# A change to a kernel

A Trainium2 kernel in raw Bass. Each change is traced through the code before it is run; then its result is given, and at the end why.

## The inputs

From the reference program:

~~~python
kernel_name = 'mk_seq_preln_d1_jaxref_r4_cf9b87'
~~~

The reference program's inputs, by name, type and shape:

~~~text
L0_attn_input_tensor: float32 [4, 1024, 256]
L0_attn_ln_gamma: float32 [256]
L0_attn_ln_beta: float32 [256]
L0_attn_W_in: float32 [256, 1160]
L0_attn_b_in: float32 [1160]
L0_attn_A_log: float32 [8]
L0_attn_D_skip: float32 [8]
L0_attn_dt_bias: float32 [8]
L0_attn_W_out: float32 [512, 256]
L0_attn_b_out: float32 [256]
L0_ffn_Wr: float32 [8, 256]
L0_ffn_br: float32 [8]
L0_ffn_Wl1: float32 [8, 256, 1024]
L0_ffn_bl1: float32 [8, 1024]
L0_ffn_Wl2: float32 [8, 512, 256]
L0_ffn_bl2: float32 [8, 256]
L0_ffn_biases_N: float32 [8]
~~~

## The kernel

This version passes the check below. Parts that the changes do not touch are left out, as marked.

~~~python
from contextlib import ExitStack
import concourse.bass as bass
from concourse import mybir
ALU = mybir.AluOpType
ACT = mybir.ActivationFunctionType
F32 = mybir.dt.float32
F32R = mybir.dt.float32r
BF16 = mybir.dt.bfloat16
I32 = mybir.dt.int32
U32 = mybir.dt.uint32
AX_X = mybir.AxisListType.X
P = 128
D = 256
# ... lines 14 to 20 left out
BATCH, SEQ = 4, 1024
TOKENS = BATCH * SEQ
CHUNKS = TOKENS // P
CPS = SEQ // P
GC = 4
GT_ = GC * P
EPS = 1e-5
NE = 8
# ... lines 29 to 36 left out
GROUP_PRODUCTS = ["u0", "u1", "bd", "cb", "cum", "z0", "z1", "z2", "z3"]
RING = len(GROUP_PRODUCTS)
class Steps:
    def __init__(self, eng, sem, base=0, per_round=0, r=0):
        self.eng, self.sem, self.base, self.per_round, self.r, self.n = eng, sem, base, per_round, r, 0
    def did(self, ins):
        self.n += 1
        ins.then_inc(self.sem, 1)
        return self.n
    def wait(self, n=None):
        n = self.n if n is None else n
        self.eng.wait_ge(self.sem, self.per_round * self.r + (self.base + n) if self.per_round else self.base + n)
    def link(self, ins):
        self.wait(self.did(ins))
# ... lines 51 to 80 left out
def mamba(nc, ctx, consts, scores, xf_dram, x, win, wout, gam, bet, bz, bcb, bx, bdt, alog, dskip, dtb, bout,
# ... lines 82 to 102 left out
    x1, u0 = sb("x1", [P, GC, D]), sb("u0", [P, GC, D])
    st = sb("st", [P, GC, 6])
    mv1, mv2 = sb("mv1", [P, GC, 2]), sb("mv2", [P, GC, 2])
    ve1, ve2, rs1, rs2 = (sb(n, [P, GC]) for n in ("ve1", "ve2", "rs1", "rs2"))
# ... lines 107 to 124 left out
    st3, mv3, ve3, rs3 = sb("st3", [P, 6]), sb("mv3", [P, 2]), sb("ve3", [P, 1]), sb("rs3", [P, 1])
    pa = [bank("pa0"), bank("pa1")]
    ps = [bank("ps0"), bank("ps1")]
    px, pg, py, po = bank("px"), bank("pg"), bank("py"), bank("po")
# ... lines 129 to 134 left out
    ut_ready, uh_ready, ul_ready, ah_ready, gt_ready, gh_ready = (
        sem(n) for n in ("ut_ready", "uh_ready", "ul_ready", "ah_ready", "gt_ready", "gh_ready"))
    x_in, xp_stored, xf_stored = ([sem(f"{n}{k}") for k in range(2)] for n in ("x_in", "xp_stored", "xf_stored"))
    stats1, rstd1, x1_ready, xr_ready, stats2, rstd2, u0_ready = (
        sem(n) for n in ("stats1", "rstd1", "x1_ready", "xr_ready", "stats2", "rstd2", "u0_ready"))
    a_full, a_free, bd_ready, sp_ready, a_ready, sil_ready = (
        sem(n) for n in ("a_full", "a_free", "bd_ready", "sp_ready", "a_ready", "sil_ready"))
    segr_ready, seg_full, l_ready, g_full, gm_ready, m_ready = (
        sem(n) for n in ("segr_ready", "seg_full", "l_ready", "g_full", "gm_ready", "m_ready"))
    x_full, xs_ready, dtx_ready, wx_ready, dxs_ready = (
        sem(n) for n in ("x_full", "xs_ready", "dtx_ready", "wx_ready", "dxs_ready"))
    n_full, st_ready, yi_full, ye_full, y_ready, yt_full, gate_ready, o_full, xp_ready = (
        sem(n) for n in ("n_full", "st_ready", "yi_full", "ye_full", "y_ready", "yt_full", "gate_ready", "o_full",
                         "xp_ready"))
    stats3, rstd3, xf_ready, xft_full, xft_ready, sc_full, sc_ready = (
        sem(n) for n in ("stats3", "rstd3", "xf_ready", "xft_full", "xft_ready", "sc_full", "sc_ready"))
    dve_did, act_did, pool_did = sem("dve_did"), sem("act_did"), sem("pool_did")
    xg_dram = x.rearrange("(g c p) d -> g p c d", p=P, c=GC)
    zero_rows = out[TOKENS:TOKENS + P, :]
    NLOADS = 13
    def par(c):
        return c % 2
    def gpar(c):
        return (c // GC) % 2, c % GC
    def cnt(s, c):
# ... lines 160 to 165 stand in the diff
        def load_x(g_dram, half_):
            sp.dma_start(xi[:, half_], g_dram).then_inc(x_in[half_], 16)
        def row(a):
            return a.partition_broadcast(P)
        load_x(xg_dram[0], 0)
        for dst, src in ((gams[:], gam), (bets[:], bet), (win_raw, win), (bzs[:], bz), (bcbs[:], bcb),
                         (bdts[:], row(bdt[0])), (dtbs[:], row(dtb[0])), (bxs[:], row(bx[0])),
                         (alogs[:], row(alog[0])), (dsk[:], row(dskip[0])), (bouts[:], row(bout[0])),
                         (wrs[:], wr), (wout_raw, wout)):
            sp.dma_start(dst, src).then_inc(c_load, 16)
        load_x(xg_dram[1], 1)
        sp.wait_ge(cleared, 1)
        sp.dma_start(zero_rows, wx[:, 0, 0:D]).then_inc(c_const, 16)
        def body(s, last):
            for c in range(CPS + 2):
                if c % GC == 0 and c < CPS and not last:
                    g = c // GC
                    sp.wait_ge(xr_ready, gcnt(s, g))
                    load_x(xg_dram[bass.ds(2 * s + (g + 2), 1)].rearrange("a p c d -> (a p) c d"), g)
                if 1 <= c <= CPS:
                    n = c - 1
                    sp.wait_ge(xp_ready, cnt(s, n))
                    sp.dma_start(out[bass.ds(s * SEQ + n * P, P), :], xp[:, par(n)]) \
                        .then_inc(xp_stored[par(n)], 16)
                    sp.wait_ge(xf_ready, cnt(s, n))
                    sp.dma_start(xf_dram[bass.ds(s * SEQ + n * P, P), :], xf[:, par(n)]) \
                        .then_inc(xf_stored[par(n)], 16)
        with sp.Fori(0, BATCH - 1) as s:
            body(s, False)
        body(BATCH - 1, True)
# ... lines 196 to 200 left out
    def _(pool):
        steps0 = Steps(pool, masks)
# ... lines 203 to 206 left out
        for t, op, base, mult, step, fill in ((ident, ALU.not_equal, 0, 1, -1, 1.0), (le, ALU.is_ge, 0, -1, 1, 0.0),
                                              (gt, ALU.is_gt, 0, 1, -1, 0.0), (lt, ALU.is_gt, 0, -1, 1, 0.0)):
            steps0.did(pool.affine_select(out=t[:], in_=t[:], compare_op=op, fill=fill, base=base,
                                          pattern=[[step, P]], channel_multiplier=mult))
        steps0.wait()
        def rstd(dst, src, n, ready, value, done):
            pool.wait_ge(ready, value)
            pool.tensor_tensor(dst, src, half[:, 0:n], ALU.pow).then_inc(done, 1)
        def residual(s, g, steps, a, b):
            h = g % 2
            pool.wait_ge(x1_ready, gcnt(s, g))
            steps.link(pool.tensor_tensor(xr[:, h, a:b], xi[:, h, a:b], x1[:, a:b], ALU.add))
            ins = pool.tensor_tensor(xr[:, h, a:b], xr[:, h, a:b],
                                     bouts[:].unsqueeze(1).to_broadcast([P, b - a, D]), ALU.add)
            if b == GC:
                ins.then_inc(xr_ready, 1)
        def segment(s, n):
            h, k = gpar(n)
            pool.wait_ge(a_ready, gcnt(s, n // GC))
            if n:
                pool.wait_ge(seg_full, cnt(s, n - 1))
            for part in range(2):
                ins = pool.tensor_tensor(segr[part][:], le[:].unsqueeze(1).to_broadcast([P, HEADS, P]),
                                         aap[part][:, h, k].bitcast(F32).unsqueeze(2).to_broadcast([P, HEADS, P]),
                                         ALU.mult)
            ins.then_inc(segr_ready, 1)
        def heads(t):
            return t.rearrange("p (h d) -> p h d", h=HEADS)
        def per_head(t):
            return t.unsqueeze(2).to_broadcast([P, HEADS, HD])
        def scaled(s, n):
            h, k = gpar(n)
            pool.wait_ge(xs_ready, cnt(s, n))
            pool.tensor_tensor(heads(dtx[:, par(n)]), heads(xs[:, par(n)]), per_head(dt[:, h, k]), ALU.mult) \
                .then_inc(dtx_ready, 1)
            pool.tensor_tensor(heads(dxs[:, par(n)]), heads(xs[:, par(n)]), per_head(dsk[:]), ALU.mult) \
                .then_inc(dxs_ready, 1)
            pool.wait_ge(a_free, gcnt(s, n // GC - 1, RING) + (GROUP_PRODUCTS.index("cum") + 3))
            pool.wait_ge(dtx_ready, cnt(s, n))
            pool.tensor_tensor(heads(wx[:, par(n)]), heads(dtx[:, par(n)]), per_head(ex[:, h, 1, k]), ALU.mult) \
                .then_inc(wx_ready, 1)
        POOL_LINKS = 4
        steps = Steps(pool, pool_did)
        rstd(rs1[:], ve1[:], GC, stats1, 1, rstd1)
        pool.wait_ge(c_load, 16 * NLOADS)
# ... lines 252 to 281 stand in the diff
        act.sem_inc(xft_ready, 1)
        act.sem_inc(sc_ready, 1)
        for k in range(2):
            act.sem_inc(xp_stored[k], 16)
            act.sem_inc(xf_stored[k], 16)
        act.wait_ge(c_load, 16 * NLOADS)
        act.mul(bzh[:], bzs[:], 0.5).then_inc(act_did, 1)
        act.activation(nega[:], alogs[:], ACT.Exp).then_inc(nega_ready, 1)
        act.wait_ge(act_did, 1)
        act.activation(winp[0][:], win_raw, ACT.Identity).then_inc(high_ready, 1)
        act.activation(woutp[0][:], wout_raw, ACT.Identity).then_inc(high_ready, 1)
        act.wait_ge(masks, 10)
        act.activation(gtr[:], gt[:], ACT.Identity).then_inc(high_ready, 1)
        def group(s, g, parts):
            h = g % 2
            for k, what in enumerate(GROUP_PRODUCTS):
                if what not in parts:
                    continue
                src = pa[k % 2]
                if what != "bd":
                    act.wait_ge(a_full, gcnt(s, g - 1, RING) + (k + 1))
                if what in ("u0", "u1"):
# ... lines 304 to 308 left out
                elif what == "bd":
                    act.wait_ge(bd_ready, gcnt(s, g))
                    act.activation(spa[:], bd[:, h, :, STATE:], ACT.Abs).then_inc(act_did, 1)
                    act.activation(spr[:], bd[:, h, :, STATE:], ACT.Relu).then_inc(a_free, 1)
                    act.wait_ge(act_did, gcnt(s, g - 1, 2) + 2)
                    act.activation(spe[:], spa[:], ACT.Exp, scale=-1.0).then_inc(act_did, 1)
                    act.wait_ge(act_did, gcnt(s, g - 1, 2) + 3)
                    act.activation(spl[:], spe[:], ACT.Ln, bias=1.0).then_inc(sp_ready, 1)
                elif what == "cb":
                    act.activation(ct[:, h], src[0:STATE, :], ACT.Identity, bias=bcbs[0:STATE])
                    act.activation(bt[:, h], src[STATE:2 * STATE, :], ACT.Identity, bias=bcbs[STATE:2 * STATE]) \
                        .then_inc(a_free, 1)
                elif what == "cum":
                    act.activation(ex[:, h].rearrange("p a c n -> p (a c n)"), src[:, 0:3 * GC * HEADS], ACT.Exp) \
                        .then_inc(a_free, 1)
                else:
                    f = int(what[1])
                    act.wait_ge(sil_ready, gcnt(s, g - 1, FB) + (f + 1))
                    act.activation(zh[:, f % 2], src[:], ACT.Identity, bias=bzh[:, f:f + 1], scale=0.5)
                    act.activation(th[:, f % 2], src[:], ACT.Tanh, bias=bzh[:, f:f + 1], scale=0.5) \
                        .then_inc(a_free, 1)
        def decay(s, n):
            act.wait_ge(seg_full, cnt(s, n))
            act.activation(lm[:, par(n), 0:4], ps[0][:].rearrange("p (h i) -> p h i", h=4), ACT.Exp)
            act.activation(lm[:, par(n), 4:8], ps[1][:].rearrange("p (h i) -> p h i", h=4), ACT.Exp) \
                .then_inc(l_ready, 1)
# ... lines 335 to 368 stand in the diff
        dve.wait_ge(scratched, 1)
        dve.sem_inc(sil_ready, 2)
        dve.wait_ge(nega_ready, 1)
        dve.wait_ge(masks, 10)
        def stats(src, ve, mv, steps, done):
            n = [steps.did(dve.bn_stats(st[:, k], src[:, k])) for k in range(GC)]
            steps.wait(n[-1])
            wait_here(dve, scratch)
            for k in range(GC):
                m = steps.did(dve.bn_aggr(mv[:, k], st[:, k]))
            steps.wait(m)
            dve.tensor_scalar(ve[:], mv[:, :, 1], EPS, None, ALU.add).then_inc(done, 1)
        def normalise(dst, src, mv, rs, done):
            for k in range(GC):
                ins = dve.tensor_scalar(dst[:, k], src[:, k], mv[:, k, 0:1], rs[:, k:k + 1], ALU.subtract, ALU.mult)
            ins.then_inc(done, 1)
        def first_stats(s, g, steps):
            dve.wait_ge(x_in[g % 2], 16 * s + 16 * (g // 2 + 1))
            stats(xi[:, g % 2], ve1, mv1, steps, stats1)
        def first_norm(s, g, steps):
            dve.wait_ge(rstd1, gcnt(s, g))
            if not (isinstance(s, int) and 2 * s + g == 0):
                dve.wait_ge(xr_ready, gcnt(s, g - 1))
            normalise(x1, xi[:, g % 2], mv1, rs1, x1_ready)
            dve.wait_ge(x1_ready, gcnt(s, g))
            stats(x1, ve2, mv2, steps, stats2)
        def second_norm(s, g):
            dve.wait_ge(rstd2, gcnt(s, g))
            if not (isinstance(s, int) and 2 * s + g == 0):
                dve.wait_ge(a_full, gcnt(s, g - 2, RING) + 2)
            normalise(u0, x1, mv2, rs2, u0_ready)
        def low_u(s, g):
            for d in range(DK):
                dve.wait_ge(a_free, gcnt(s, g - 1, RING) + (d + 3))
                dve.tensor_tensor(utp[1][:, g % 2, d], ut[:, d], utp[0][:, g % 2, d].bitcast(F32), ALU.subtract) \
                    .then_inc(ul_ready, 1)
        def steps_dt(s, g, steps):
            h = g % 2
            dve.wait_ge(sp_ready, gcnt(s, g))
            steps.link(dve.tensor_tensor(dt[:, h], spr[:], spl[:], ALU.add))
            steps.link(dve.scalar_tensor_tensor(aa[:, h], dt[:, h], -1.0,
                                                nega[:].unsqueeze(1).to_broadcast([P, GC, HEADS]), ALU.mult, ALU.mult))
            steps.link(dve.tensor_copy(aap[0][:, h], aa[:, h]))
            dve.tensor_tensor(aap[1][:, h], aa[:, h], aap[0][:, h].bitcast(F32), ALU.subtract).then_inc(a_ready, 1)
        def by_token(s, g):
            n = GC * (STATE + HEADS)
            dve.wait_ge(a_full, gcnt(s, g - 1, RING) + (GROUP_PRODUCTS.index("bd") + 1))
            dve.tensor_tensor(bd[:, g % 2], pa[0][:, 0:n].rearrange("p (c n) -> p c n", c=GC),
                              bdts[:].unsqueeze(1).to_broadcast([P, GC, STATE + HEADS]), ALU.add).then_inc(bd_ready, 1)
        def silu(s, g):
            for f in range(FB):
                dve.wait_ge(a_free, gcnt(s, g - 1, RING) + (GROUP_PRODUCTS.index(f"z{f}") + 3))
                dve.scalar_tensor_tensor(sil[:, g % 2, f], th[:, f % 2], 1.0, zh[:, f % 2], ALU.add, ALU.mult) \
                    .then_inc(sil_ready, 1)
        def inner_x(s, n):
            dve.wait_ge(x_full, cnt(s, n))
            dve.tensor_tensor(xs[:, par(n)], px[:], bxs[:], ALU.add).then_inc(xs_ready, 1)
        def masked(s, n):
            dve.wait_ge(g_full, cnt(s, n))
            dve.tensor_tensor(gm[:, par(n)], pg[:, 0:P], le[:], ALU.mult).then_inc(gm_ready, 1)
        def mixing(s, n):
            dve.wait_ge(gm_ready, cnt(s, n))
            dve.wait_ge(l_ready, cnt(s, n))
            dve.tensor_tensor(lm[:, par(n)], lm[:, par(n)],
# ... lines 433 to 444 stand in the diff
            dve.tensor_tensor(new, new, pg[0:STATE, :], ALU.add).then_inc(st_ready, 1)
        def gate(s, n):
            h, k = gpar(n)
            dve.wait_ge(yt_full, cnt(s, n))
            dve.wait_ge(sil_ready, gcnt(s, n // GC, FB) + 2)
            dve.tensor_tensor(gT[:].rearrange("p (f t) -> p f t", f=FB),
                              py[:].rearrange("p (f t) -> p f t", f=FB), sil[:, h, :, k * P:(k + 1) * P], ALU.mult) \
                .then_inc(gt_ready, 1)
        def gate_low(s, n):
            dve.wait_ge(gh_ready, cnt(s, n))
            dve.wait_ge(gt_ready, cnt(s, n))
            dve.tensor_tensor(gTp[1][:, par(n)], gT[:], gTp[0][:, par(n)].bitcast(F32), ALU.subtract) \
                .then_inc(gate_ready, 1)
        def residual(s, n, steps):
            h, k = gpar(n)
            dve.wait_ge(o_full, cnt(s, n))
            dve.wait_ge(xp_stored[par(n)], s * (8 * CPS) + 16 * (n // 2 + 1))
            dve.tensor_tensor(xp[:, par(n)], po[:, 0:D], xr[:, h, k], ALU.add).then_inc(xp_ready, 1)
            dve.wait_ge(xp_ready, cnt(s, n))
            a = steps.did(dve.bn_stats(st3[:], xp[:, par(n)]))
            steps.wait(a)
            wait_here(dve, scratch)
            steps.link(dve.bn_aggr(mv3[:], st3[:]))
            dve.tensor_scalar(ve3[:], mv3[:, 1:2], EPS, None, ALU.add).then_inc(stats3, 1)
        def last_norm(s, n):
            dve.wait_ge(rstd3, cnt(s, n))
            dve.wait_ge(xf_stored[par(n)], s * (8 * CPS) + 16 * (n // 2 + 1))
            dve.tensor_scalar(xf[:, par(n)], xp[:, par(n)], mv3[:, 0:1], rs3[:], ALU.subtract, ALU.mult) \
                .then_inc(xf_ready, 1)
        def output(s, n, steps):
            h, k = gpar(n)
# ... lines 476 to 483 stand in the diff
                steps.link(dve.tensor_tensor(yy, py[:], yy, ALU.add))
                dve.tensor_tensor(yy, yy, dxs[:, par(n)], ALU.add).then_inc(y_ready, 1)
            else:
                dve.tensor_tensor(yy, py[:], dxs[:, par(n)], ALU.add).then_inc(y_ready, 1)
        steps = Steps(dve, dve_did)
        dve.wait_ge(high_ready, 2)
        dve.tensor_tensor(winp[1][:], win_raw, winp[0][:].bitcast(F32), ALU.subtract).then_inc(parts_ready, 1)
        dve.tensor_tensor(woutp[1][:], wout_raw, woutp[0][:].bitcast(F32), ALU.subtract).then_inc(parts_ready, 1)
        first_stats(0, 0, steps)
        first_norm(0, 0, steps)
        second_norm(0, 0)
        low_u(0, 0)
        dve.wait_ge(parts_ready, 2)
        steps.link(dve.tensor_tensor(bdts[:, STATE:], bdts[:, STATE:], dtbs[:], ALU.add))
        by_token(0, 0)
        steps_dt(0, 0, steps)
        silu(0, 0)
# ... lines 501 to 552 stand in the diff
        pe.wait_ge(high_ready, 3)
        pe.wait_ge(parts_ready, 2)
        def group(s, g, parts):
            h = g % 2
            for k, what in enumerate(GROUP_PRODUCTS):
                if what not in parts:
                    continue
                dst = pa[k % 2]
                pe.wait_ge(a_free, gcnt(s, g - 1, RING) + max(k + 1, 2))
                if what in ("u0", "u1"):
                    d = int(what[1])
                    pe.wait_ge(u0_ready, gcnt(s, g))
                    for c in range(GC):
                        ins = pe.transpose(dst[:, c * P:(c + 1) * P], u0[:, c, d * P:(d + 1) * P], ident[:])
                elif what == "bd":
                    pe.wait_ge(ul_ready, gcnt(s, g, 2))
                    n0 = STATE + HEADS
                    for c in range(GC):
                        for d in range(DK):
                            ins = split_matmul(pe, dst[:, c * n0:(c + 1) * n0],
                                               [u[:, h, d, c * P:(c + 1) * P] for u in utp],
                                               [w[:, d, PROJ - n0:PROJ] for w in winp], d == 0, d == DK - 1)
                elif what == "cb":
# ... lines 576 to 578 left out
                elif what == "cum":
                    pe.wait_ge(a_ready, gcnt(s, g))
# ... lines 581 to 587 left out
                        ins = split_matmul(pe, dst[:], [w[:, d, f * P:(f + 1) * P] for w in winp],
                                           [u[:, h, d] for u in utp], d == 0, d == DK - 1)
                ins.then_inc(a_full, 1)
        def inner_x(s, n):
            h, k = gpar(n)
            if n:
                pe.wait_ge(xs_ready, cnt(s, n - 1))
            for d in range(DK):
                ins = split_matmul(pe, px[:], [u[:, h, d, k * P:(k + 1) * P] for u in utp],
                                   [w[:, d, INNER:2 * INNER] for w in winp], d == 0, d == DK - 1)
            ins.then_inc(x_full, 1)
        def scores_cb(s, n):
            h, k = gpar(n)
            pe.wait_ge(segr_ready, cnt(s, n))
            if n:
                pe.wait_ge(l_ready, cnt(s, n - 1))
                pe.wait_ge(xft_ready, s * CPS + (max(n - 3, 0) + 1))
                pe.wait_ge(sc_ready, s * CPS + (max(n - 3, 0) + 1))
            for j in range(2):
                for part in (1, 0):
                    ins = pe.matmul(ps[j][:], gtr[:], segr[part][:, 4 * j:4 * j + 4].rearrange("p h i -> p (h i)"),
# ... lines 609 to 618 stand in the diff
            h, k = gpar(n)
            pe.wait_ge(wx_ready, cnt(s, n))
            pe.wait_ge(gm_ready, cnt(s, n))
            pe.matmul(pg[0:STATE, :], bd[:, h, k, 0:STATE], wx[:, par(n)], start=True, stop=True).then_inc(n_full, 1)
        def transposed(s, n):
            pe.wait_ge(y_ready, cnt(s, n))
            for f in range(FB):
                ins = pe.transpose(py[:, f * P:(f + 1) * P], y[:, par(n), f * P:(f + 1) * P], ident[:])
# ... lines 627 to 632 stand in the diff
            ins.then_inc(o_full, 1)
# ... lines 634 to 647 stand in the diff
            pe.wait_ge(l_ready, cnt(s, exps))
            pe.wait_ge(sc_ready, s * CPS + (n + 1))
            for d in range(DK):
                ins = pe.transpose(ps[0][:, d * P:(d + 1) * P], xf[:, par(n), d * P:(d + 1) * P], ident[:])
            ins.then_inc(xft_full, 1)
        def router(s, n):
            pe.wait_ge(xft_ready, s * CPS + (n + 2))
            for d in range(DK):
                ins = pe.matmul(ps[1][:, 0:NE], xft[:, par(n), d], wrs[:, d], start=d == 0, stop=d == DK - 1)
            ins.then_inc(sc_full, 1)
# ... lines 658 to 696 stand in the diff
        return ctx.enter_context(nc.sbuf_tensor(name, shape, dt))
    def sem(name):
        return ctx.enter_context(nc.semaphore(name))
    lt, ones = consts["lt"], consts["ones"]
    te = [P, CHUNKS, NE]
    brs, bns = sb("brs", [P, NE]), sb("bns", [P, NE])
    ebs, eb_rest, eb3 = sb("ebs", [P, NE * EB // P]), sb("eb_rest", [P, NE * EB // P]), \
        sb("eb3", [P, 3, NE * EB // P], BF16)
    top, wts, biased, cand = sb("top", [P, CHUNKS]), sb("wts", te), sb("biased", te), sb("cand", te)
    pick = sb("pick", [P, TOPK, CHUNKS, NE])
    order = sb("order", [P, NE])
    val = sb("val", [P, TOPK, CHUNKS])
    total = sb("total", [P, CHUNKS])
    chosen = sb("chosen", te)
    before = [sb("before0", te), sb("before1", te)]
    many, iota_k = sb("many", [P, NE, CHUNKS]), sb("iota_k", [P, CHUNKS])
    tiles = sb("tiles", [P, NE])
    upto = [sb("upto0", [P, NE]), sb("upto1", [P, NE])]
    base = sb("base", [P, NE])
    slot, slots = sb("slot", te), sb("slots", [P, TOPK, CHUNKS])
    slot_i, tile_i, row_i = (sb(n, [P, CHOICES], I32) for n in ("slot_i", "tile_i", "row_i"))
# ... lines 718 to 748 left out
    def _(pool):
        for t, pattern, start, mult in ((order[:], [[-1, NE]], NE, 0), (iota_k[:], [[P, CHUNKS]], 0, 0),
                                        (iota_r[:], [[1, P]], 0, 0), (iota_t[:], [[1, TILES]], 0, 0),
                                        (token1[:], [[0, TOPK], [P, CHUNKS]], 1, 1), (spare[:], [[0, 1]], TOKENS + 1, 1)):
            pool.iota(t, pattern=pattern, base=start, channel_multiplier=mult,
# ... lines 754 to 766 left out
    def _(dve):
        steps = Steps(dve, did)
# ... lines 769 to 824 left out
        do(dve.tensor_tensor(base[:], last_tile[:], tiles[:], ALU.subtract))
# ... lines 826 to 828 left out
        do(dve.scalar_tensor_tensor(slot[:], per_expert(base), float(P), slot[:], ALU.mult, ALU.add))
# ... lines 830 to 871 left out
def experts(nc, ctx, consts, tab, w1s, w2s, b3, xf_dram, out):
# ... lines 873 to 900 left out
    def _(pool):
# ... lines 902 to 912 left out
        def body(i, last):
# ... lines 914 to 926 left out
        body(0, False)
        with pool.Fori(1, ROUNDS - 1) as i:
            body(i, False)
        body(ROUNDS - 1, True)
        pool.wait_ge(added, 16 * TILES)
    @block.scalar
    def _(act):
# ... lines 934 to 946 left out
        def body(i, last):
            for j in range(UNROLL):
                if not last or j + 2 < UNROLL:
                    xt_copy(i, j + 2)
                if not last or j + 1 < UNROLL:
                    tanh(i, j + 1)
                ht_copy(i, j)
        with act.Fori(0, ROUNDS - 1) as i:
            body(i, False)
        body(ROUNDS - 1, True)
    @block.vector
    def _(dve):
# ... lines 959 to 975 left out
        def body(i, last, first=False):
            for j in range(UNROLL):
                if not last or j + 1 < UNROLL:
                    swiglu(i, j + 1)
                weigh(i, j)
        body(0, False)
        with dve.Fori(1, ROUNDS - 1) as i:
            body(i, False)
        body(ROUNDS - 1, True)
    @block.tensor
    def _(pe):
# ... lines 987 to 1034 left out
        def body(i, last):
            for j in range(UNROLL):
                if not last or j + 2 < UNROLL:
                    transpose_x(i, j + 2)
                more, guard = not last or j + 1 < UNROLL, not (isinstance(i, int) and i == 0 and j == 0)
                if more:
                    up(i, j + 1, 0, guard)
                transpose_h(i, j)
                if more:
                    up(i, j + 1, 1, guard)
                down(i, j)
        body(0, False)
        with pe.Fori(1, ROUNDS - 1) as i:
            body(i, False)
        body(ROUNDS - 1, True)
def kernel(**inputs):
# ... lines 1051 to 1083 left out
    return r.results[0]["out_rows"][:TOKENS].reshape(BATCH, SEQ, D)
~~~

## The check

Each version is built for the chip and then run in the instruction-level simulator with its race detector on. The run must end, and the outputs must be finite and agree with the reference within bounds. A version can fail by a data race, a semaphore race, a deadlock, NaN or inf, wrong values, a read of memory that it has not written, or a refusal by the build. The simulator fills memory that was never written with NaN and refuses most reads of bytes that still belong to an earlier tile. The race detector takes semaphore waits and drains, with what follows from them, as order. Queue order serves between TensorE's matmuls and transposes, except in the row-tile case below; on another engine it does not order a compute instruction's write after an earlier compute instruction's read, whatever the distance. It also counts as data races, when nothing orders them, two engines on one PSUM bank and 32-partition quadrant, reads included; two matmuls from different row tiles of one tiling mode into one bank and quadrant; and two Pool instructions in which different Q7 cores both read or both write the same 16 partitions, the cores being counted from each operand's start partition. A wait on an engine's compute instruction covers its earlier compute instructions. Most reads of SBUF or PSUM bytes last written under another tensor's name are refused, padding included.

## Change 1, to the kernel above

~~~diff
--- before.py
+++ after.py
@@ -160,6 +160,13 @@
         return s * CPS + (c + 1)
     def gcnt(s, g, per=1):
         return s * (2 * per) + per * (g + 1)
+    def states(s, n):
+        return s * (CPS - 1) + (n // CPS) * (CPS - 1) + (n % CPS + 1)
+    FIRST, ROUND = range(2), range(2, CPS + 2)
+    def here(n, end):
+        return 0 <= n and not (end and n >= CPS)
+    def group_here(g, end):
+        return not (end and g >= 2)
     block = ctx.enter_context(nc.Block())
     @block.sync
     def _(sp):
@@ -252,30 +259,35 @@
         residual(0, 0, steps, 0, GC)
         rstd(rs2[:], ve2[:], GC, stats2, 1, rstd2)
         segment(0, 0)
+        rstd(rs1[:], ve1[:], GC, stats1, 2, rstd1)
         pool.wait_ge(c_const, 16)
         scaled(0, 0)
-        def body(s, nxt):
-            steps = Steps(pool, pool_did, base=1, per_round=POOL_LINKS, r=s)
-            for c in range(CPS + 1):
-                ahead = c < CPS - 1 or (nxt and c == CPS - 1)
-                g = c // GC + 1
-                prepares = c < CPS and (g == 1 or nxt)
-                if ahead:
-                    segment(s, c + 1)
-                if prepares and c % GC == 1:
-                    rstd(rs2[:], ve2[:], GC, stats2, gcnt(s, g), rstd2)
-                if ahead:
-                    scaled(s, c + 1)
-                if prepares and c % GC == 0:
-                    rstd(rs1[:], ve1[:], GC, stats1, gcnt(s, g), rstd1)
-                if c:
-                    rstd(rs3[:], ve3[:], 1, stats3, cnt(s, c - 1), rstd3)
-                if prepares and c % GC in (1, 2):
-                    a = 2 * (c % GC - 1)
-                    residual(s, g, steps, a, a + 2)
+        segment(0, 1)
+        def step(s, c, end, steps):
+            k, g = c % GC, c // GC + 1
+            if here(c + 1, end):
+                scaled(s, c + 1)
+            if here(c - 1, end):
+                rstd(rs3[:], ve3[:], 1, stats3, cnt(s, c - 1), rstd3)
+            if k == 0 and group_here(g, end):
+                rstd(rs2[:], ve2[:], GC, stats2, gcnt(s, g), rstd2)
+            if here(c + 2, end):
+                segment(s, c + 2)
+            if k in (1, 2) and group_here(g, end):
+                residual(s, g, steps, 2 * (k - 1), 2 * k)
+            if k == 2 and group_here(g + 1, end):
+                rstd(rs1[:], ve1[:], GC, stats1, gcnt(s, g + 1), rstd1)
+        for c in FIRST:
+            step(0, c, False, steps)
+        base = steps.n
         with pool.Fori(0, BATCH - 1) as s:
-            body(s, True)
-        body(BATCH - 1, False)
+            steps = Steps(pool, pool_did, base=base, per_round=POOL_LINKS, r=s)
+            for c in ROUND:
+                step(s, c, False, steps)
+            assert steps.n == POOL_LINKS
+        steps = Steps(pool, pool_did, base=base, per_round=POOL_LINKS, r=BATCH - 1)
+        for c in ROUND:
+            step(BATCH - 1, c, True, steps)
     @block.scalar
     def _(act):
         act.sem_inc(a_free, 2)
@@ -335,34 +347,37 @@
         def gate_high(s, n):
             act.wait_ge(gt_ready, cnt(s, n))
             act.activation(gTp[0][:, par(n)], gT[:], ACT.Identity).then_inc(gh_ready, 1)
-        def router(s, n):
+        def turned(s, n):
             act.wait_ge(xft_full, cnt(s, n))
             act.activation(xft[:, par(n)].rearrange("p d t -> p (d t)"), ps[0][:, 0:D], ACT.Identity) \
                 .then_inc(xft_ready, 1)
+        def score(s, n):
             act.wait_ge(sc_full, cnt(s, n))
             act.activation(scores[:, bass.ds(s * CPS + n, 1)], ps[1][:, 0:NE].unsqueeze(1), ACT.Identity) \
                 .then_inc(sc_ready, 1)
         group(0, 0, GROUP_PRODUCTS)
         decay(0, 0)
-        def body(s, nxt):
-            for c in range(CPS):
-                g, k = c // GC + 1, c % GC
-                if c:
-                    gate_high(s, c - 1)
-                if c < CPS - 1 or nxt:
-                    decay(s, c + 1)
-                if k == 1 and (g == 1 or nxt):
-                    group(s, g, ["u0", "u1"])
-                if c >= 2:
-                    router(s, c - 2)
-                if g == 1 or nxt:
-                    group(s, g, STAGES[k])
-            gate_high(s, CPS - 1)
-            router(s, CPS - 2)
-            router(s, CPS - 1)
+        def step(s, c, end):
+            k, g = c % GC, c // GC + 1
+            if here(c + 1, end):
+                decay(s, c + 1)
+            if here(c, end):
+                gate_high(s, c)
+            if k == 1 and group_here(g, end):
+                group(s, g, ["u0", "u1"])
+            if here(c - 2, end):
+                turned(s, c - 2)
+            if group_here(g, end):
+                group(s, g, STAGES[k])
+            if here(c - 2, end):
+                score(s, c - 2)
+        for c in FIRST:
+            step(0, c, False)
         with act.Fori(0, BATCH - 1) as s:
-            body(s, True)
-        body(BATCH - 1, False)
+            for c in ROUND:
+                step(s, c, False)
+        for c in ROUND:
+            step(BATCH - 1, c, True)
     @block.vector
     def _(dve):
         dve.memset(scratch[:], 0.0).then_inc(scratched, 1)
@@ -433,12 +448,12 @@
                               gm[:, par(n)].unsqueeze(1).to_broadcast([P, HEADS, P]), ALU.mult).then_inc(m_ready, 1)
         def state(s, n, steps):
             h, k = gpar(n)
-            dve.wait_ge(n_full, s * (CPS - 1) + (n + 1))
-            if n == 0:
+            dve.wait_ge(n_full, states(s, n))
+            if n % CPS == 0:
                 dve.tensor_copy(hst[:, 1], pg[0:STATE, :]).then_inc(st_ready, 1)
                 return
             new = hst[:, par(n + 1)]
-            dve.wait_ge(st_ready, s * (CPS - 1) + n)
+            dve.wait_ge(st_ready, states(s, n - 1))
             steps.link(dve.tensor_tensor(new.rearrange("p (h d) -> p h d", h=HEADS),
                                          hst[:, par(n)].rearrange("p (h d) -> p h d", h=HEADS),
                                          ex[0:STATE, h, 2, k].unsqueeze(2).to_broadcast([STATE, HEADS, HD]), ALU.mult))
@@ -476,8 +491,8 @@
             dve.wait_ge(yi_full, cnt(s, n))
             dve.wait_ge(dxs_ready, cnt(s, n))
             yy = y[:, par(n)]
-            if n:
-                dve.wait_ge(ye_full, s * (CPS - 1) + n)
+            if n % CPS:
+                dve.wait_ge(ye_full, states(s, n - 1))
                 steps.link(dve.tensor_tensor(yy.rearrange("p (h d) -> p h d", h=HEADS),
                                              po[:].rearrange("p (h d) -> p h d", h=HEADS),
                                              ex[:, h, 0, k].unsqueeze(2).to_broadcast([P, HEADS, HD]), ALU.mult))
@@ -501,52 +516,51 @@
         inner_x(0, 0)
         masked(0, 0)
         mixing(0, 0)
+        first_stats(0, 1, steps)
+        def step(s, c, end, steps):
+            k, g = c % GC, c // GC + 1
+            if here(c, end):
+                output(s, c, steps)
+                if c % CPS != CPS - 1:
+                    state(s, c, steps)
+            if here(c + 1, end):
+                inner_x(s, c + 1)
+            if here(c, end):
+                gate(s, c)
+            if here(c + 1, end):
+                masked(s, c + 1)
+                mixing(s, c + 1)
+            if here(c - 1, end):
+                residual(s, c - 1, steps)
+            if here(c, end):
+                gate_low(s, c)
+            if k == 2 and group_here(g, end):
+                steps_dt(s, g, steps)
+            if k == 0 and group_here(g, end):
+                first_norm(s, g, steps)
+            if here(c - 1, end):
+                last_norm(s, c - 1)
+            if k == 2 and group_here(g + 1, end):
+                first_stats(s, g + 1, steps)
+            if k == 0 and group_here(g, end):
+                second_norm(s, g)
+            if k == 1 and group_here(g, end):
+                low_u(s, g)
+                by_token(s, g)
+            if k == 3 and group_here(g, end):
+                silu(s, g)
+        for c in FIRST:
+            step(0, c, False, steps)
         base = steps.n
-        def body(s, nxt, per_round):
-            steps = Steps(dve, dve_did, base=base, per_round=per_round, r=s)
-            for c in range(CPS):
-                ahead = c < CPS - 1 or nxt
-                g, k = c // GC + 1, c % GC
-                prepares = g == 1 or nxt
-                if c:
-                    gate(s, c - 1)
-                if c < CPS - 1:
-                    state(s, c, steps)
-                if c:
-                    gate_low(s, c - 1)
-                if prepares and k == 1:
-                    second_norm(s, g)
-                if ahead:
-                    inner_x(s, c + 1)
-                    masked(s, c + 1)
-                if prepares and k == 0:
-                    first_stats(s, g, steps)
-                if prepares and k == 2:
-                    steps_dt(s, g, steps)
-                if c:
-                    residual(s, c - 1, steps)
-                if prepares and k == 1:
-                    low_u(s, g)
-                output(s, c, steps)
-                if c:
-                    last_norm(s, c - 1)
-                if ahead:
-                    mixing(s, c + 1)
-                if prepares and k == 0:
-                    first_norm(s, g, steps)
-                if prepares and k == 1:
-                    by_token(s, g)
-                if prepares and k == 3:
-                    silu(s, g)
-            gate(s, CPS - 1)
-            gate_low(s, CPS - 1)
-            residual(s, CPS - 1, steps)
-            last_norm(s, CPS - 1)
-            return steps.n
         DVE_STEPS = 2 * (4 * GC + 3) + (CPS - 2) + 2 * CPS + 2 * (CPS - 1)
         with dve.Fori(0, BATCH - 1) as s:
-            assert body(s, True, DVE_STEPS) == DVE_STEPS
-        body(BATCH - 1, False, DVE_STEPS)
+            steps = Steps(dve, dve_did, base=base, per_round=DVE_STEPS, r=s)
+            for c in ROUND:
+                step(s, c, False, steps)
+            assert steps.n == DVE_STEPS
+        steps = Steps(dve, dve_did, base=base, per_round=DVE_STEPS, r=BATCH - 1)
+        for c in ROUND:
+            step(BATCH - 1, c, True, steps)
     @block.tensor
     def _(pe):
         pe.wait_ge(masks, 10)
@@ -609,10 +623,10 @@
                                     start=part == 1, stop=part == 0)
             ins.then_inc(seg_full, 1)
             pe.wait_ge(a_free, gcnt(s, n // GC - 1, RING) + (GROUP_PRODUCTS.index("cb") + 3))
-            if n == CPS:
+            if n % CPS:
+                pe.wait_ge(st_ready, states(s, n - 1))
+            elif n:
                 pe.wait_ge(gm_ready, cnt(s, n - 1))
-            elif n:
-                pe.wait_ge(st_ready, s * (CPS - 1) + n)
             pe.matmul(pg[:, 0:P], bt[:, h, k * P:(k + 1) * P], ct[:, h, k * P:(k + 1) * P], start=True, stop=True) \
                 .then_inc(g_full, 1)
         def new_state(s, n):
@@ -627,6 +641,8 @@
             ins.then_inc(yt_full, 1)
         def out_proj(s, n):
             pe.wait_ge(gate_ready, cnt(s, n))
+            if (n + 1) % CPS == 0:
+                pe.wait_ge(xp_ready, cnt(s, n - 1))
             for f in range(FB):
                 ins = split_matmul(pe, po[:, 0:D], [g[:, par(n), f * P:(f + 1) * P] for g in gTp],
                                    [w[:, f] for w in woutp], f == 0, f == FB - 1)
@@ -634,14 +650,17 @@
         def within(s, n):
             pe.wait_ge(m_ready, cnt(s, n))
             pe.wait_ge(dtx_ready, cnt(s, n))
+            if n:
+                pe.wait_ge(gt_ready, cnt(s, n - 1))
             for hh in range(HEADS):
                 ins = pe.matmul(py[:, hh * HD:(hh + 1) * HD], lm[:, par(n), hh], dtx[:, par(n), hh * HD:(hh + 1) * HD],
                                 start=True, stop=True)
             ins.then_inc(yi_full, 1)
         def across(s, n):
             h, k = gpar(n)
-            pe.wait_ge(st_ready, s * (CPS - 1) + n)
-            pe.wait_ge(xp_ready, cnt(s, n - 1))
+            pe.wait_ge(st_ready, states(s, n - 1))
+            if n >= 2:
+                pe.wait_ge(xp_ready, cnt(s, n - 2))
             pe.matmul(po[:], ct[:, h, k * P:(k + 1) * P], hst[:, par(n)], start=True, stop=True).then_inc(ye_full, 1)
         def turn_xf(s, n, exps):
             pe.wait_ge(xf_ready, cnt(s, n))
@@ -658,39 +677,38 @@
         group(0, 0, GROUP_PRODUCTS)
         inner_x(0, 0)
         scores_cb(0, 0)
-        def body(s, nxt):
-            for c in range(CPS):
-                ahead = c < CPS - 1 or nxt
-                if c < CPS - 1:
-                    new_state(s, c)
-                if c:
-                    transposed(s, c - 1)
-                if ahead:
-                    inner_x(s, c + 1)
-                    scores_cb(s, c + 1)
-                if c:
-                    out_proj(s, c - 1)
-                if c >= 2:
-                    turn_xf(s, c - 2, c + 1 if ahead else c)
-                within(s, c)
-                g, k = c // GC + 1, c % GC
-                if k == 1 and (g == 1 or nxt):
-                    group(s, g, ["u0", "u1"])
-                if c:
-                    across(s, c)
-                if c >= 2:
-                    router(s, c - 2)
-                if g == 1 or nxt:
-                    group(s, g, STAGES[k])
-            transposed(s, CPS - 1)
-            out_proj(s, CPS - 1)
-            turn_xf(s, CPS - 2, CPS if nxt else CPS - 1)
-            router(s, CPS - 2)
-            turn_xf(s, CPS - 1, CPS if nxt else CPS - 1)
-            router(s, CPS - 1)
+        within(0, 0)
+        def step(s, c, end):
+            k, g = c % GC, c // GC + 1
+            if here(c, end) and c % CPS != CPS - 1:
+                new_state(s, c)
+            if here(c + 1, end):
+                inner_x(s, c + 1)
+            if here(c, end):
+                transposed(s, c)
+            if here(c + 1, end):
+                scores_cb(s, c + 1)
+            if here(c - 1, end):
+                out_proj(s, c - 1)
+            if k == 1 and group_here(g, end):
+                group(s, g, ["u0", "u1"])
+            if here(c - 2, end):
+                turn_xf(s, c - 2, c + 1 if here(c + 1, end) else CPS - 1)
+            if group_here(g, end):
+                group(s, g, STAGES[k])
+            if here(c - 2, end):
+                router(s, c - 2)
+            if here(c + 1, end):
+                if (c + 1) % CPS:
+                    across(s, c + 1)
+                within(s, c + 1)
+        for c in FIRST:
+            step(0, c, False)
         with pe.Fori(0, BATCH - 1) as s:
-            body(s, True)
-        body(BATCH - 1, False)
+            for c in ROUND:
+                step(s, c, False)
+        for c in ROUND:
+            step(BATCH - 1, c, True)
 STAGES = [[], ["bd"], ["cb", "cum"], ["z0", "z1", "z2", "z3"]]
 def route(nc, ctx, consts, scores, tab, w1s, w2s, b3, w1, w2, eb, br, bn):
     def sb(name, shape, dt=F32):
~~~

### Trace

1. Hunks in order.
 - Helpers: `states`, `FIRST` (c=0,1), `ROUND` (c=2..9), `here`, `group_here`.
 - Pool: steps reordered; `segment` two chunks ahead; `rstd1` one group ahead; links rebased.
 - Act: `router` split into `turned` and `score`; `gate_high(c)` moves into step c.
 - DVE: `state` and `output` use `states` and `n % CPS`; the new `step` touches gT, xp, xf, x1, mv1, po, py.
 - PE: `scores_cb` guard on pg; `out_proj` gains an xp_ready wait when (n+1)%8==0; `within` gains gt_ready; `across` waits xp_ready(n-2); new order.

2. Indices. Round s covers c=2..9, and c=2 of s+1 is c=10 of s. At c=9 Pool emits `segment(s,11)`; the next round starts with `segment(s+1,4)`, which is chunk 12. With `end`, chunks stop at 7 and groups at 1. `score` runs n=0..7 each round, so its columns are s*8+0..7. Every engine emits each chunk once.

3. `states`: n=0 gives 7s+1, n=6 gives 7s+7, n=8 gives 7s+8, n=9 gives 7s+9. `new_state` and `state` skip c=7, so n_full and st_ready rise seven per sequence. `across` runs for n=1..7, 9 and 10, also seven per sequence. `states(s, n-1)` is called only when n%8 is not 0, so it never names the missing state 7.

4. Do the asserted counts hold? DVE in ROUND: per group 8+8+3=19, twice is 38. `state` links for n=2,3,4,5,6,9 make 6, `residual` 2*8=16, `output` 2*7=14. The total is 74, and DVE_STEPS = 38+6+16+14 = 74. Pool links fall at c=2,5,6,9, which is 4. Its base is 1+1=2, taken after FIRST.

5. Bank po. PE order is across(c+1) in step c, then out_proj(c) in step c+1, then across(c+2). Can out_proj(c) overwrite po while output(c+1) reads it? `transposed(c+1)` stands before it and waits y_ready(c+1). across(c+2) waits xp_ready(c), the read by residual(c). At n=8 there is no across, so out_proj(7) follows out_proj(6); the new `pe.wait_ge(xp_ready, cnt(s, n - 1))` fires since (7+1)%8==0. across(9) then waits xp_ready(7). All po handovers are held.

6. Bank py. within(c), output(c) reads, transposed(c) waits y_ready(c), gate(c) reads, and within(c+1) waits gt_ready(c) by its new line. At n=8 this is gt_ready(7), from step 7.

7. Bank pg. scores_cb(n) waits st_ready `states(s, n - 1)` for n%8 nonzero; n=8 waits gm_ready(7), which suffices since new_state(7) does not exist. new_state(n) waits gm_ready(n). No reader is left open.

8. Banks ps0 and ps1. xft_ready and sc_ready start at 1. scores_cb(c+1) waits 8s+(c-1), meaning score(c-3) and turned(c-3) are done; both belong to step c-1. The clamp acts only for n=1,2 in FIRST. turn_xf(c-2) waits l_ready(c+1) and sc_ready for score(c-3). In the end round c=7,8,9 use chunk 7. The router waits xft_ready n+2, which is turned(n). Act places turned, group, score against PE's turn_xf, group, router, so neither waits on something behind it.

9. gT is single. gate(c+1) writes it after gate_low(c) read it, both on DVE, where queue order gives nothing. gate(c+1) waits yt_full(c+1); transposed(c+1) waited y_ready(c+1), whose DVE instruction comes after gate_low(c). A wait covers earlier ones, so the read is finished. gTp: out_proj(n-2) is at PE step n-1, before transposed(n), which gate(n) waited for.

10. hst[1] at chunk 8: across(7) reads it at PE step 6. `tensor_copy` waits n_full `states(s,8)`, a later PE instruction. state(6)'s write was waited for by across(7). The slots are right: state(8) fills 1, and across(9) reads par(9)=1.

11. Does skipping new_state(7) open wx, dtx or xs? scaled(9) overwrites dtx[1], last read on Pool by the wx op of chunk 7. scaled(9) waits xs_ready(9), which rests on x_full(9). PE issues that after new_state(8), which waited wx_ready(8) and so covers chunk 7. xs[0] at n=8 is held by new_state(6).

12. mv1, ve1 and rs1 now sit filled from k=2 to the next k=0. first_stats(g+1) comes after first_norm(g), which waited rstd1(g), so ve1 is free; the wait inside `stats` comes before mv1 is written. Pool's rs1 write waits stats1(g+1), later than first_norm(g). The prologue's `stats1, 2` is raised by first_stats(0,1) after mixing(0,0), which needs segment(0,0), already issued, and not `scaled(0, 0)`. No cycle there.

13. xi loads. first_stats(s,2) waits x_in[0] at 16s+32. SP issues that load at its c=0, after xf_ready(s-1,7), done at DVE c=8 of the round before. first_stats(s,3) at c=6 wants 16s+32 on x_in[1]; SP issues it at c=4 after xf_ready(s,2), from step 3. Both arrive.

14. xr. Pool writes group g at steps 4(g-1)+1 and +2 after x1_ready(g), and first_norm(g) follows residual(4(g-1)-1) on DVE, so the old readers are done. For reads, first_norm(g+1) waits xr_ready(g). In the end round no first_norm(3,2) exists: who orders residual(3,4) at step 5? last_norm(2) at step 3 waits rstd3(2), a Pool instruction after both parts.

15. xf: last_norm(n) writes at step n+1, and turn_xf(n-2) is at PE step n. output(n+1) waits yi_full(n+1), issued after it. In the end round n=7 has no output(8), but residual(7) waits o_full(7), after turn_xf(5). xp, st3, mv3 and ve3 are held by xp_stored, the self waits and rstd3. lm: decay(n) waits seg_full(n), after within(n-2).

16. Deadlock inside a step.
 - k=1: PE's bd waits low_u, last but one on DVE; DVE ahead of it needs transposed(c), scores_cb(c+1), out_proj(c-1) and rstd3, all issued before the stall.
 - k=2: cum waits steps_dt, which follows residual(c-1). Pool's segment(4) waits a_ready from it, after rstd3.
 - k=3: Act's z2 waits the first silu, and DVE reaches it without across or within.
 - k=0: rstd3 precedes rstd2 on Pool. DVE runs first_norm, last_norm, second_norm, so it matches.

17. Lines 304 to 308 (the ut copies) are left out; the order of u, low_u and bd for a group keeps its semaphore values. The group buffers utp, bd, ct, bt, ex, dt and sil are rewritten at steps whose last old readers are at least two steps earlier, with PE or DVE waits between.

18. Weighing: no fault was found. The riskiest access is out_proj(7) over po with no across between, closed by the added xp_ready wait; next is the gT rewrite, closed through y_ready and yt_full. The forecast is that the version will pass, with the remaining risk in some missed same-engine write after read.

Verdict before the run: it passes the check (chance of passing: 87 in 100).

### Result

The version passed the check.

## Why change 1 passed

A near version deadlocked:

~~~text
DeadlockException: Deadlock detected!
simulate(): machine quiescent with 17 timeline(s) still parked — deadlock:
  Core 0: DVE waits for PL, PL waits for DVE.
  The program has branches, so an instruction said to be still to come may never run.
  Core 0: DVE is stuck at I-1239 (EventSemaphore, just before kernel.py:487): rstd3 (Sem154) is 1 and must be >= 2. PL I-329 (TensorTensor, kernel.py:221) would add 1, but comes 2 instructions after I-325, where PL is stuck; 14 more instructions would add to it.
  Co
~~~

From that version to this one:

~~~diff
--- before.py
+++ after.py
@@ -268,6 +268,4 @@
             if here(c + 1, end):
                 scaled(s, c + 1)
-            if k == 2 and group_here(g + 1, end):
-                rstd(rs1[:], ve1[:], GC, stats1, gcnt(s, g + 1), rstd1)
             if here(c - 1, end):
                 rstd(rs3[:], ve3[:], 1, stats3, cnt(s, c - 1), rstd3)
@@ -278,4 +276,6 @@
             if k in (1, 2) and group_here(g, end):
                 residual(s, g, steps, 2 * (k - 1), 2 * k)
+            if k == 2 and group_here(g + 1, end):
+                rstd(rs1[:], ve1[:], GC, stats1, gcnt(s, g + 1), rstd1)
         for c in FIRST:
             step(0, c, False, steps)
~~~

The easiest place to break is the Pool queue at k == 2, where Pool and DVE wait on each other in turn. DVE's `step` runs `last_norm(s, c - 1)`, which waits on `rstd3`. Only afterwards does it run `first_stats(s, g + 1, steps)`, which raises `stats1`. Pool must therefore issue the `rstd3` operation before it blocks on `stats1`. This version does so: `rstd(rs3[:], ...)` is second in Pool's `step`, and `rstd(rs1[:], ...)` is last.

The near version put `rstd(rs1[:], ...)` ahead of it. At c=2 its Pool waited for `stats1` to reach gcnt(0, 2) = 3. DVE had not reached `first_stats(0, 2)`, because `last_norm(0, 1)` needed `rstd3` to reach 2. The message reports that value: `rstd3` is 1 and must be 2, and its producer I-329 comes after I-325, where Pool is stuck. The message does not say what I-325 is; it is likely the `stats1` wait.

The rule comes from the code: each engine runs its waits in program order, so where the other engine needs an increment of this engine before it raises the awaited semaphore, this engine must issue that increment ahead of its wait. The old kernel also had `rs1` before `rs3` on Pool, but its DVE ran `first_stats` before `last_norm`.

The trace in hindsight. The forecast was right. Steps 5 to 10 closed the memory risks in po, py, pg, ps0, ps1, gT and hst, and the counts in step 4 (74 and 4) recount correctly. The deciding hazard was only half examined. Step 12 treats the early `rstd1` for overwriting and for the prologue cycle. Step 16 at k=2 names `segment(4)` and `rstd3`, but never sets Pool's `rstd1` wait against `last_norm` standing before `first_stats` on DVE. Step 17 rests partly on the left-out ut copies and gives a general claim without tracing each buffer. The pass settles these doubts for the simulator only; a chip run is not run.

To carry over. When a change reorders software-pipeline steps on several engines, set each moved wait against the other engine's order at that same step: every increment the other engine needs before it raises the awaited semaphore must be issued ahead of the wait.
